# A change to a kernel

A Trainium2 kernel in raw Bass. Each change is traced through the code before it is run; then its result is given, and at the end why.

## The inputs

From the reference program:

~~~python
kernel_name = 'mk_lm_tower_d2_tok_ids768_r4_9cca65'
~~~

The reference program's inputs, by name, type and shape:

~~~text
x: int32 [4, 1024]
L0_tok_embed_matrix: float32 [50257, 192]
L0_attn_W_in: float32 [192, 384]
L0_attn_conv_w: float32 [192, 1, 3]
L0_attn_conv_b: float32 [192]
L0_attn_B: float32 [192, 8]
L0_attn_C: float32 [192, 8]
L0_attn_D: float32 [192]
L0_attn_W_out: float32 [192, 192]
L0_ffn_g1: float32 [192]
L0_ffn_b1: float32 [192]
L0_ffn_g2: float32 [192]
L0_ffn_b2: float32 [192]
L0_ffn_Wr: float32 [192]
L0_ffn_br: float32 []
L0_ffn_Wq: float32 [192, 192]
L0_ffn_bq: float32 [192]
L0_ffn_Wk: float32 [192, 192]
L0_ffn_bk: float32 [192]
L0_ffn_Wv: float32 [192, 192]
L0_ffn_bv: float32 [192]
L0_ffn_Wo: float32 [192, 192]
L0_ffn_bo: float32 [192]
L0_ffn_Wm: float32 [192, 192]
L0_ffn_bm: float32 [192]
L0_ffn_W1: float32 [192, 768]
L0_ffn_bf1: float32 [768]
L0_ffn_W2: float32 [768, 192]
L0_ffn_bf2: float32 [192]
L1_attn_w_attn: float32 [192, 576]
L1_attn_b_attn: float32 [576]
L1_attn_w_proj: float32 [192, 192]
L1_attn_b_proj: float32 [192]
L1_attn_w_mem: float32 [192, 384]
L1_attn_b_mem: float32 [384]
L1_attn_w_alpha: float32 [384, 192]
L1_attn_b_alpha: float32 [192]
L1_attn_memory_features: float32 [1, 100, 192]
L1_ffn_w1: float32 [768, 192]
L1_ffn_g1: float32 [192]
L1_ffn_w2: float32 [192, 768]
L1_ffn_g2: float32 [768]
~~~

## The kernel

This version passes the check below. Parts that the changes do not touch are left out, as marked.

~~~python
from contextlib import ExitStack
import concourse.bass as bass
from concourse import mybir
F32 = mybir.dt.float32
BF16 = mybir.dt.bfloat16
I32 = mybir.dt.int32
ALU = mybir.AluOpType
ACT = mybir.ActivationFunctionType
AX = mybir.AxisListType
P = 128
D = 192
CH = 96
NB = 4
L = 1024
T = L // P
# ... lines 16 to 24 stand in the diff
MSP = 104
NSEL = max(1, int(round(0.15 * L)))
QC = NSEL // 2
QP = 80
# ... lines 29 to 32 left out
K_PARTS = (0, 1, 0, 2, 0, 1)
KP = 6 * DH
NH = 2
STEPS = 5
# ... lines 37 to 43 stand in the diff
SUMS_AT = LAG - 1
MAX_AT = 6
VEC_LINKS = 193
def plan_units():
    first = [("max", 0, u) for u in range(SCORE_UNITS)]
    maxima = [("max", h, u) for h in range(1, H) for u in range(SCORE_UNITS)]
    steps = []
    for i in range(NSTEP):
        h, j = i // 10, i % 10
        count = 3 if i < 6 else MAX_PATTERN[j]
        units, maxima = maxima[:count], maxima[count:]
        if j == 9:
            units.append(("ctx", h, 0))
        if j == 4 and h > 0:
            units.append(("ctx", h - 1, 1))
        steps.append(units)
    assert not maxima
    return first, steps, [("ctx", H - 1, 1)]
FIRST_UNITS, STEP_UNITS, LAST_UNITS = plan_units()
# ... lines 63 to 76 stand in the diff
        def sb(name, shape, dt=F32):
            return ctx.enter_context(nc.sbuf_tensor(name, shape, dt))
        def pb(name, shape, dt=F32):
            return ctx.enter_context(nc.psum_tensor(name, shape, dt))
        def sem(name):
            return ctx.enter_context(nc.semaphore(name))
# ... lines 83 to 117 left out
        vm = sb("vm", [MS, H, VW])
        G = sb("G", [P, T, D])
        X = sb("X", [P, T, D])
        U = sb("U", [P, T, D])
        HP = sb("HP", [P, T, D])
        HS = sb("HS", [P, T, D])
        st = sb("st", [P, T, 6])
        mv = sb("mv", [P, T, 2])
# ... lines 126 to 132 stand in the diff
        XS = big[0:CH, 2052:2052 + 2 * L].rearrange("p (c n) -> p c n", c=2)
        CUM = big[0:CH, 4100:4100 + 2 * L].rearrange("p (c n) -> p c n", c=2)
        hid = big[:, 0:FC * L].rearrange("p (f n) -> p f n", f=FC)
        BT = big[0:CH, 0:2 * L].rearrange("p (c n) -> p c n", c=2)
        HG = big[:, 0:T * F].rearrange("p (t f) -> p t f", t=T)
        rawq = sb("rawq", [P, H * L // 2])
        QS = rawq[0:KP + 4, :].bitcast(BF16).rearrange("p (h n) -> p h n", h=H)
        Y1 = rawq[0:CH, 0:2 * L].rearrange("p (c n) -> p c n", c=2)
        Z = rawq[0:CH, 2 * L:4 * L].rearrange("p (c n) -> p c n", c=2)
        PSEL = rawq[:, 4 * L:4 * L + T * 2 * QP].rearrange("p (t n) -> p t n", t=T)
        KS = sb("KS", [KP + 4, H, L], BF16)
        QS0 = sb("QS0", [KP + 4, H, 2 * QP], BF16)
# ... lines 145 to 165 stand in the diff
        XQT = rawq[0:CH, 768:1792].bitcast(BF16).rearrange("p (c n) -> p c n", c=2)
        HQ = rawq[:, 2560:3328].bitcast(BF16)
        HQT = rawq[:, 1792:2560].bitcast(BF16).rearrange("p (t f) -> p t f", t=2)
        NTS = sb("NTS", [CH + 1, 2, 2 * QP])
        CX = sb("CX", [QP, 2, D])
        CXT = sb("CXT", [CH + 1, 2, 2 * QP])
        ATS = sb("ATS", [QP, 2, D])
# ... lines 173 to 175 left out
        rank = sb("rank", [P, T])
        notsel = sb("notsel", [P, T])
        junk = sb("junk", [P, L])
        junk2 = sb("junk2", [P, P])
# ... lines 180 to 189 stand in the diff
        qsc = sb("qsc", [P, T])
        qinv = sb("qinv", [P, T])
        gsc = sb("gsc", [P, T])
        ss = sb("ss", [P, T])
        wsum = sb("wsum", [P, 2])
        memt = junk[0:CH + 1, 0:2 * MS].rearrange("p (c n) -> p c n", c=2)
        memn = junk[0:MS, 2 * P:2 * P + D]
        splm = srow[0:CH, 0:3 * MSP].bitcast(BF16).rearrange("p (a c n) -> p a c n", a=3, c=2)
        ST = [pb("ST0", [P, 2 * HALF]), pb("ST1", [P, 2 * HALF])]
        S = [pb("S0", [P, HALF]), pb("S1", [P, HALF])]
        PV = pb("PV", [P, HALF])
        MT = pb("MT", [P, 2 * HALF], BF16)
        MTf = MT[:, :].bitcast(F32)
        ring4 = [ST[0][:, 0:HALF], ST[0][:, HALF:2 * HALF], ST[1][:, 0:HALF], ST[1][:, HALF:2 * HALF]]
        O = [PV[:, :], MTf]
        scr_k = nc.dram_tensor("scr_k", (3, D, L), BF16, kind="Internal").ap()
        scr_q = nc.dram_tensor("scr_q", (3, D, L), BF16, kind="Internal").ap()
        scr_q0 = nc.dram_tensor("scr_q0", (3, D, 2 * QP), BF16, kind="Internal").ap()
# ... lines 208 to 214 stand in the diff
        s = {n: sem("s_" + n) for n in names}
        block = ctx.enter_context(nc.Block())
        ovw = out.rearrange("b (t p) d -> b p t d", p=P)
        def cm(w, p=CH):
            return w.rearrange("(c p) n -> p c n", p=p)
        def stack(scr, c, part):
            return scr[part, c * CH:(c + 1) * CH, :].rearrange("(h p) n -> p h n", p=DH)
# ... lines 222 to 226 left out
        def _(sp):
            n = [0]
            def load(dst, src):
                sp.dma_start(dst, src, allow_slow_non_contiguous=True).then_inc(s["loaded"], 16)
# ... lines 231 to 260 left out
            for c in range(2):
                for j in range(6):
                    sp.dma_start(ksm[DH * j:DH * j + DH, 6 * c:6 * c + 6, :], stack(scr_m, c, K_PARTS[j])).then_inc(s["mr"], 16)
            def restack(b, src, scr, dst, parts, group, kw, kr, uses, use):
                for c in range(2):
                    sp.wait_ge(s["lo"], b * 14 + group + 2 * c + 2)
                    sp.dma_start(scr[:, c * CH:(c + 1) * CH, :].rearrange("a r n -> r a n"), src[:, :, c, :]).then_inc(s[kw[c]], 16)
                for c in range(2):
                    sp.wait_ge(s[kw[c]], (b * uses + use + 1) * 16)
                    for j in range(6):
                        sp.dma_start(dst[DH * j:DH * j + DH, 6 * c:6 * c + 6, :], stack(scr, c, parts[j])).then_inc(s[kr[c]], 16)
            with sp.Fori(0, NB) as b:
                restack(b, spl, scr_k, KS, K_PARTS, 0, ("kw0", "kw1"), ("kr0", "kr1"), 2, 0)
                sp.wait_ge(s["lo"], b * 14 + 6)
# ... lines 275 to 277 left out
                for c in range(2):
                    for j in range(6):
                        sp.dma_start(QS0[DH * j:DH * j + DH, 6 * c:6 * c + 6, :], stack(scr_q0, c, Q_PARTS[j])).then_inc(s["q0r"], 16)
                for c in range(2):
                    for src, scr, count, w in ((spl, scr_k, 8, ("kw0", "kw1")), (splq, scr_q, 10, ("qw0", "qw1"))):
                        sp.wait_ge(s["lo"], b * 14 + count + 4 * c)
                        sp.dma_start(scr[:, c * CH:(c + 1) * CH, :].rearrange("a r n -> r a n"), src[:, :, c, :]).then_inc(s[w[c]], 16)
                    for scr, dst, parts, w, count, rd in ((scr_k, KS, K_PARTS, ("kw0", "kw1"), b * 32 + 32, ("kr0", "kr1")),
                                                          (scr_q, QS, Q_PARTS, ("qw0", "qw1"), b * 16 + 16, ("qr0", "qr1"))):
                        sp.wait_ge(s[w[c]], count)
                        for j in range(6):
                            sp.dma_start(dst[DH * j:DH * j + DH, 6 * c:6 * c + 6, :], stack(scr, c, parts[j])).then_inc(s[rd[c]], 16)
        LOADED = loads[0] * 16
        @block.gpsimd
        def _(g):
            k = [0]
            def link(ins):
                k[0] += 1
                ins.then_inc(s["plink"], 1)
                g.wait_ge(s["plink"], k[0])
# ... lines 298 to 325 left out
            def inverse_deviation(b, n, second=None):
# ... lines 327 to 335 left out
                g.tensor_tensor(rnn[:], rnn[:], rn[:], ALU.mult).then_inc(s["rstd"], 1)
            for b in range(NB):
                if b == 0:
                    g.wait_ge(s["tokens"], 16)
                else:
                    g.wait_ge(s["h1"], b * 4)
                for t in range(T):
                    g.indirect_dma_start(G[:, t, :], None, A["L0_tok_embed_matrix"][:],
# ... lines 344 to 358 stand in the diff
                rsqrt(rn[:], tp[:], RMS_EPS).then_inc(s["hrms"], 1)
        @block.tensor
        def _(pe):
            pe.wait_ge(s["consts"], 12)
            pe.wait_ge(s["filled"], 3)
            pe.wait_ge(s["loaded"], LOADED)
            for c in range(2):
                nc.tensor.transpose(S[0][0:CH, c * P:c * P + MS], memn[:, c * CH:(c + 1) * CH], ident[0:MS, 0:MS]).then_inc(s["pp"], 1)
# ... lines 367 to 377 left out
            nc.tensor.matmul(PV[:, 1:2], ones[0:CH, :], wsum[0:CH, 1:2], start=True, stop=True).then_inc(s["pp"], 1)
# ... lines 379 to 406 left out
            def project(b, group, w, off, src, width, spans, chunks=(0, 1)):
                i = group
                for m in chunks:
                    for j in range(spans):
                        if i >= 4:
                            pe.wait_ge(s["resid"], b * 14 + i - 3)
                        for c in range(2):
                            r = CH + c
                            ins = nc.tensor.matmul(ring4[i % 4][0:CH, 0:width], w[0:r, c, off + m * CH:off + (m + 1) * CH],
                                                   src[0:r, c, j * width:(j + 1) * width], start=c == 0, stop=c == 1)
                        ins.then_inc(s["proj"], 1)
                        i += 1
            def values(b, use, w, off):
# ... lines 420 to 426 stand in the diff
                            ins = nc.tensor.matmul(O[i % 2][:, (t % 2) * D:(t % 2 + 1) * D], XT[0:r, c, t * P:(t + 1) * P],
                                                   w[0:r, c, off:off + D], start=c == 0, stop=c == 1)
                    ins.then_inc(s["vproj"], 1)
            with pe.Fori(0, NB) as b:
                turn(b, 0, X, "xnorm", (8, 1, 2))
# ... lines 432 to 458 left out
                for t in range(T):
                    if t == 0:
                        pe.wait_ge(s["resid"], b * 14 + 4)
# ... lines 462 to 483 left out
                def units0(h, us):
                    for u in us:
                        n = 4 * h + u
                        pe.wait_ge(s["reduced"], b * NUNITS + n + 1)
                        nc.tensor.matmul(S[n % 2][0:QP, :], QS0[0:KP, h, (u // 2) * QP:(u // 2 + 1) * QP],
                                         KS[0:KP, h, (u % 2) * HALF:(u % 2 + 1) * HALF], start=True, stop=True).then_inc(s["units"], 1)
                def maxrow0(h):
                    pe.wait_ge(s["rowmax"], b * 24 + h + 1)
                    pe.wait_ge(s["mcopied"], b * 24 + h + 1)
                    for q in range(2):
                        ins = nc.tensor.transpose(MT[KP:KP + 2, q * QP:(q + 1) * QP], nms[0:QP, h % 2, q, 0, :], identb[0:QP, 0:QP])
                    ins.then_inc(s["mturned"], 1)
                def exps0(h):
                    pe.wait_ge(s["mcopied"], b * 24 + h + 2)
                    for i in range(3):
                        n = 3 * h + i
                        pe.wait_ge(s["ex0"], b * 36 + n + 1)
                        for kt in range(3 * i, min(3 * i + 3, T)):
                            ins = nc.tensor.matmul(ring4[n % 4][:, (kt - 3 * i) * 2 * QP:(kt - 3 * i + 1) * 2 * QP], KS[0:KP + 2, h, kt * P:(kt + 1) * P],
# ... lines 503 to 516 stand in the diff
                pe.wait_ge(s["vcopied"], b * 8 + 4)
                pe.wait_ge(s["resid"], b * 14 + 6)
                units0(0, range(4))
                units0(1, range(2))
                maxrow0(0)
                units0(1, range(2, 4))
                for h in range(H):
# ... lines 524 to 535 left out
                pe.wait_ge(s["acc0"], b * 2 + 2)
# ... lines 537 to 539 left out
                ins.then_inc(s["ctxr"], 1)
                pe.wait_ge(s["ctxn"], b * 1 + 1)
# ... lines 542 to 590 left out
                def unit(what):
                    n = UNIT_AT[what]
                    kind, h, u = what
                    if kind == "ctx":
                        pe.wait_ge(s["accout"], b * 2 * H + 2 * h + u + 1)
                    pe.wait_ge(s["reduced"], b * NUNITS + n + 1)
                    if kind == "ctx":
                        for t in range(4):
                            ins = nc.tensor.transpose(S[n % 2][:, t * P:(t + 1) * P], acc_out[:, u, t * P:(t + 1) * P], ident[:])
                    elif u < 16:
                        ins = nc.tensor.matmul(S[n % 2][:, :], QS[0:KP, h, (u // 2) * P:(u // 2 + 1) * P], KS[0:KP, h, (u % 2) * HALF:(u % 2 + 1) * HALF],
                                               start=True, stop=True)
                    else:
                        for t in range(4):
                            qt = 4 * (u - 16) + t
                            ins = nc.tensor.matmul(S[n % 2][:, t * MSP:t * MSP + MS], QS[0:KP, h, qt * P:(qt + 1) * P], ksm[0:KP, h, 0:MS], start=True, stop=True)
                    ins.then_inc(s["units"], 1)
                def maxrow(h):
                    pe.wait_ge(s["rowmax"], b * 24 + 12 + h + 1)
                    pe.wait_ge(s["mcopied"], b * 24 + 12 + h + 1)
                    for t in range(T):
                        ins = nc.tensor.transpose(MT[KP:KP + 4, t * P:(t + 1) * P], nms[:, h % 2, t, :, :].rearrange("p a c -> p (a c)"), identb[:])
                    ins.then_inc(s["mturned"], 1)
                def scores(i):
                    h, half, k = i // 10, i // 5 % 2, i % 5
                    pe.wait_ge(s["exps"], b * NSTEP + i + 1)
                    if i % 10 == 0:
                        pe.wait_ge(s["mcopied"], b * 24 + 12 + h + 2)
                    queries = QS[0:KP + 4, h, half * HALF:(half + 1) * HALF]
                    if k < 4:
                        for kt in (2 * k, 2 * k + 1):
                            ins = nc.tensor.matmul(ST[i % 2][:, (kt % 2) * HALF:(kt % 2 + 1) * HALF], KS[0:KP + 4, h, kt * P:(kt + 1) * P], queries, start=True, stop=True)
                    else:
# ... lines 624 to 644 stand in the diff
                pe.wait_ge(s["vcopied"], b * 8 + 8)
                pe.wait_ge(s["mr"], 192)
                pe.wait_ge(s["resid"], b * 14 + 14)
                for what in FIRST_UNITS:
                    unit(what)
                maxrow(0)
                for i in range(NSTEP):
# ... lines 652 to 655 left out
                    units = STEP_UNITS[i]
# ... lines 657 to 731 left out
        def _(act):
            A_ = nc.scalar.activation
            act.wait_ge(s["consts"], 12)
            act.wait_ge(s["filled"], 3)
            act.wait_ge(s["pp"], 2)
            A_(memt[0:CH, :, :], S[0][0:CH, 0:2 * P].rearrange("p (c n) -> p c n", c=2)[:, :, 0:MS], ACT.Copy).then_inc(s["pa"], 1)
            act.wait_ge(s["pp"], 3)
            A_(splm[:, 0, :, 0:MS], S[1][0:CH, 0:2 * P].rearrange("p (c n) -> p c n", c=2)[:, :, 0:MS], ACT.Copy).then_inc(s["hi"], 1)
            act.wait_ge(s["pp"], 4)
            A_(vm[:, :, 0:DH], ST[0][0:MS, 0:D].rearrange("p (h d) -> p h d", h=H), ACT.Copy).then_inc(s["pa"], 1)
            act.wait_ge(s["pd"], 1)
            A_(splm[:, 1, :, 0:MS], R1[:, 0, 0:2 * MSP].rearrange("p (c n) -> p c n", c=2)[:, :, 0:MS], ACT.Copy).then_inc(s["pa"], 1)
# ... lines 744 to 747 left out
            A_(wb2[:, 3:6, :], ST[0][:, HALF:2 * HALF].bitcast(BF16)[:, 0:3 * D].rearrange("p (f d) -> p f d", f=3), ACT.Copy).then_inc(s["evac"], 2)
# ... lines 749 to 758 left out
            def cut(b, group, pieces, width):
                def mid(i):
                    dst, m, j = pieces[i - group]
                    act.wait_ge(s["resid"], b * 14 + i + 1)
                    A_(dst[:, 1, m, j * width:(j + 1) * width], R1[:, i % 2, 0:width], ACT.Copy).then_inc(s["mid"], 1)
                for i in range(group, group + len(pieces)):
                    dst, m, j = pieces[i - group]
                    act.wait_ge(s["proj"], b * 14 + i + 1)
                    A_(dst[:, 0, m, j * width:(j + 1) * width], ring4[i % 4][0:CH, 0:width], ACT.Copy).then_inc(s["hi"], 1)
# ... lines 768 to 785 stand in the diff
                for i in range(8):
                    m, half = i // 2, i % 2
                    act.wait_ge(s["inproj"], b * 8 + i + 1)
                    if m < 2:
                        A_(XC[:, m, 2 + half * HALF:2 + (half + 1) * HALF], ring4[i % 4][0:CH, :], ACT.Copy).then_inc(s["inproj_out"], 1)
                    else:
                        A_(Z[:, m - 2, half * HALF:(half + 1) * HALF], ring4[i % 4][0:CH, :], ACT.Silu).then_inc(s["inproj_out"], 1)
                for c in range(2):
                    act.wait_ge(s["conv"], b * 2 + c + 1)
                    A_(XS[:, c, :], Y1[:, c, :], ACT.Silu).then_inc(s["silu"], 1)
                evac(b, 1, XT, 2, 3)
                act.wait_ge(s["logit"], b + 1)
                A_(sc1[:], PV[:, 0:T], ACT.Exp, scale=-1.0).then_inc(s["expz"], 1)
                cut(b, 0, PIECES_K0, HALF)
                act.wait_ge(s["srow_turned"], b + 1)
                A_(srow[:], ST[0][:, :], ACT.Copy).then_inc(s["srow_copied"], 1)
                act.wait_ge(s["gathersel"], b + 1)
# ... lines 803 to 809 stand in the diff
                def sums0(g):
                    act.wait_ge(s["pv0"], b * H + (g + 1) * H // 2 + 2)
                    A_(acc0[:, g, :], PV[:, 0:3 * 2 * QP], ACT.Copy).then_inc(s["acc0"], 1)
                mcopy0(0)
                for h in range(H):
                    for i in range(3):
                        n = 3 * h + i
# ... lines 817 to 825 stand in the diff
                    if h == H // 2:
                        sums0(0)
                sums0(1)
                act.wait_ge(s["ctxt"], b + 1)
                A_(CXT[0:CH, :, :], ST[0][0:CH, 0:4 * QP].rearrange("p (c n) -> p c n", c=2), ACT.Copy).then_inc(s["ctxtc"], 1)
                act.wait_ge(s["att"], b + 1)
                A_(ATS[:, :, :], ST[1][0:QP, 0:2 * D].rearrange("p (q d) -> p q d", q=2), ACT.Copy).then_inc(s["atts"], 1)
                evac(b, 2, XT, 4, 5)
                for i in range(12):
                    act.wait_ge(s["hidden"], b * 12 + i + 1)
                    A_(hid[:, i % FC, (i // FC) * HALF:(i // FC + 1) * HALF], ring4[i % 4], ACT.Gelu).then_inc(s["gelu"], 1)
                evac(b, 3, XT)
# ... lines 838 to 844 stand in the diff
                        act.wait_ge(s["units"], b * NUNITS + UNIT_AT["ctx", (j - 2) // 2, j % 2] + 1)
                    A_(acc_out[:, j % 2, :], PV[:, :], ACT.Copy).then_inc(s["accout"], 1)
                act.wait_ge(s["qw0"], b * 16 + 16)
                act.wait_ge(s["qw1"], b * 16 + 16)
                for i in range(NSTEP):
                    h, k = i // 10, i % STEPS
# ... lines 851 to 866 stand in the diff
                for i in range(4):
                    act.wait_ge(s["alpha"], b * 4 + i + 1)
                    if i >= 2:
                        act.wait_ge(s["fusedx"], b * 4 + i - 1)
                    A_(e2[:, i % 2, :, :], O[i % 2][:, 0:2 * D].rearrange("p (t d) -> p t d", t=2), ACT.Exp, scale=-1.0).then_inc(s["alphae"], 1)
                evac(b, 6, XT)
                for i in range(4):
                    half, c = i // 2, i % 2
                    act.wait_ge(s["qturned"], b * 4 + i + 1)
                    A_(XQT[:, c, half * HALF:(half + 1) * HALF], S[i % 2][0:CH, :].bitcast(BF16)[:, 0:HALF], ACT.Copy).then_inc(s["qcopied"], 1)
                for t in range(T):
                    act.wait_ge(s["bhid"], b * 8 + t + 1)
                    A_(HG[:, t, :], ST[t % 2][:, 0:F], ACT.Gelu, scale=gsc[:, t:t + 1]).then_inc(s["bgelu"], 1)
# ... lines 880 to 882 left out
                    A_(junk[:, 0:F], HG[:, t, :], ACT.Square, accum_out=ss[:, t:t + 1]).then_inc(s["hss"], 1)
                for t in range(T):
# ... lines 885 to 887 left out
                    A_(HQT[:, t % 2, :], S[t % 2][:, :].bitcast(BF16)[:, 0:F], ACT.Copy).then_inc(s["hcopied"], 1)
# ... lines 889 to 892 left out
        def _(ve):
            v = nc.vector
            k = [0]
            at = {"b": None, "base": 0}
            def link(ins):
                k[0] += 1
                ins.then_inc(s["vlink"], 1)
                if at["b"] is None:
                    ve.wait_ge(s["vlink"], k[0])
                else:
                    ve.wait_ge(s["vlink"], at["b"] * VEC_LINKS + at["base"] + k[0])
            v.memset(nmp[:], 0.0).then_inc(s["reduced"], 2)
            v.memset(nms[:].rearrange("p a t c d -> p (a t c d)"), 0.0).then_inc(s["mcopied"], 1)
            v.memset(rec[:], 0.0).then_inc(s["ex0"], 4)
            v.memset(e2[:, 0, 0, 0:8], 0.0).then_inc(s["exps"], 2)
            v.memset(e2[:, 0, 0, 8:16], 0.0).then_inc(s["pv"], RING)
# ... lines 909 to 915 stand in the diff
            v.memset(ksm[KP:KP + 2, :, :], 0.0).then_inc(s["filled"], 1)
            ve.wait_ge(s["filled"], 3)
            ve.wait_ge(s["consts"], 12)
            ve.wait_ge(s["loaded"], LOADED)
            link(v.memset(PV[:, :], 0.0))
            link(v.tensor_tensor(bmat[:], bmat[:], cmat[:], ALU.mult))
            link(v.tensor_reduce(cols[:, :, 6], bmat[:], AX.X, ALU.add))
            ve.wait_ge(s["hi"], 1)
            kmem = S[1][0:CH, 0:2 * P].rearrange("p (c n) -> p c n", c=2)[:, :, 0:MS]
            res = R1[:, 0, 0:2 * MSP].rearrange("p (c n) -> p c n", c=2)[:, :, 0:MS]
            v.tensor_tensor(res, kmem, splm[:, 0, :, 0:MS], ALU.subtract).then_inc(s["pd"], 1)
            ve.wait_ge(s["pa"], 3)
            v.tensor_tensor(splm[:, 2, :, 0:MS], res, splm[:, 1, :, 0:MS], ALU.subtract).then_inc(s["pd"], 1)
            w1, w2 = X[:, 0:FC, :], HG[0:CH, 0:2, :]
            v.tensor_reduce(wsum[:, 0:1], w1, AX.XY, ALU.add, apply_absolute_value=True)
            v.tensor_reduce(wsum[0:CH, 1:2], w2, AX.XY, ALU.add, apply_absolute_value=True).then_inc(s["pd"], 1)
# ... lines 932 to 956 left out
            def cut(b, group, pieces, width):
                def low(i):
                    dst, m, j = pieces[i - group]
                    ve.wait_ge(s["mid"], b * 14 + i + 1)
                    v.tensor_tensor(dst[:, 2, m, j * width:(j + 1) * width], R1[:, i % 2, 0:width], dst[:, 1, m, j * width:(j + 1) * width],
                                    ALU.subtract).then_inc(s["lo"], 1)
                for i in range(group, group + len(pieces)):
                    dst, m, j = pieces[i - group]
                    ve.wait_ge(s["hi"], b * 14 + i + 2)
                    if i >= 2:
                        ve.wait_ge(s["lo"], b * 14 + i - 1)
                    v.tensor_tensor(R1[:, i % 2, 0:width], ring4[i % 4][0:CH, 0:width], dst[:, 0, m, j * width:(j + 1) * width],
                                    ALU.subtract).then_inc(s["resid"], 1)
# ... lines 970 to 990 stand in the diff
                stats(b, 0, G)
                normalise(0, G, rn)
                for c in range(2):
# ... lines 994 to 996 left out
                    link(v.tensor_scalar(Y1[:, c, :], XC[:, c, 2:L + 2], convw[:, c, 2:3], cols[:, c, 0:1], ALU.mult, ALU.add))
                    link(v.scalar_tensor_tensor(out=Y1[:, c, :], in0=XC[:, c, 1:L + 1], scalar=convw[:, c, 1:2], in1=Y1[:, c, :], op0=ALU.mult, op1=ALU.add))
                    v.scalar_tensor_tensor(out=Y1[:, c, :], in0=XC[:, c, 0:L], scalar=convw[:, c, 0:1], in1=Y1[:, c, :], op0=ALU.mult, op1=ALU.add).then_inc(s["conv"], 1)
                for c in range(2):
# ... lines 1001 to 1006 left out
                    v.tensor_tensor(CUM[:, c, :], CUM[:, c, :], Z[:, c, :], ALU.mult).then_inc(s["gated"], 1)
                ve.wait_ge(s["stored"], b * 16 + 16)
                for i in range(4):
                    ve.wait_ge(s["outproj"], b * 4 + i + 1)
                    v.tensor_tensor(HS[:, 2 * i:2 * i + 2, :], O[i % 2][:, 0:2 * D].rearrange("p (t d) -> p t d", t=2), G[:, 2 * i:2 * i + 2, :], ALU.add).then_inc(s["h1"], 1)
# ... lines 1012 to 1018 left out
                v.reciprocal(sc[:], sc1[:]).then_inc(s["score"], 1)
# ... lines 1020 to 1029 left out
                v.tensor_tensor(rank[:], rank[:], cnt[:, 2, :], ALU.add).then_inc(s["picks"], 1)
# ... lines 1031 to 1036 left out
                for q in range(2):
                    ins = v.tensor_scalar(PT[0:QC, q, :], ST[0][0:QC, :], rowslot[0:QC, q:q + 1], None, ALU.is_equal)
                ins.then_inc(s["pt"], 1)
                ve.wait_ge(s["pooled"], b + 1)
                link(v.tensor_scalar(pool3[:, 0:1], ST[1][0:CH, 2:3], 1e-6, None, ALU.add))
                link(v.reciprocal(pool3[:, 1:2], pool3[:, 0:1]))
                link(v.tensor_scalar(pool3[:, 2:5], ST[1][0:CH, 0:3], pool3[:, 1:2], None, ALU.mult))
                link(v.tensor_tensor(pool3[:, 5:7], pool3[:, 2:4], cols[:, :, 2], ALU.mult))
# ... lines 1045 to 1052 stand in the diff
                    if n > 0:
                        ve.wait_ge(s["rowmax"], b * 24 + n)
                    link(v.tensor_reduce(nm[0:rows, 0:tiles, 0:1], nmp[0:rows, 0:tiles, :], AX.X, ALU.max, negate=True))
                    link(v.tensor_copy(nms[0:rows, h % 2, 0:tiles, 0:kinds, 0], nm[0:rows, 0:tiles, 0:kinds]))
                    v.tensor_tensor(nms[0:rows, h % 2, 0:tiles, 0:kinds, 1], nm[0:rows, 0:tiles, 0:kinds], nms[0:rows, h % 2, 0:tiles, 0:kinds, 0],
                                    ALU.subtract).then_inc(s["rowmax"], 1)
                for h in range(H):
                    for u in range(4):
                        n = 4 * h + u
                        ve.wait_ge(s["units"], b * NUNITS + n + 1)
                        v.tensor_reduce(nmp[0:QP, u // 2, u % 2:u % 2 + 1], S[n % 2][0:QP, :], AX.X, ALU.max).then_inc(s["reduced"], 1)
                    ve.wait_ge(s["reduced"], b * NUNITS + 4 * h + 6)
                    if h >= 2:
                        ve.wait_ge(s["mturned"], b * 24 + h - 1)
                    chain(h, h, QP, 2, 1)
# ... lines 1068 to 1079 stand in the diff
                    o = O[t % 2]
                    link(v.scalar_tensor_tensor(out=HP[:, t, :], in0=o[:, 0:D], scalar=notsel[:, t:t + 1], in1=U[:, t, :], op0=ALU.mult, op1=ALU.add))
                    v.tensor_tensor(HP[:, t, :], HP[:, t, :], o[:, D:2 * D], ALU.add).then_inc(s["merged"], 1)
                ve.wait_ge(s["merged"], b * 8 + 8)
                stats(b, 2, HP)
                normalise(2, HP, rn)
                link(v.tensor_tensor(HS[:], HS[:], HP[:], ALU.add))
                for i in range(4):
                    ve.wait_ge(s["ffn"], b * 4 + i + 1)
                    v.tensor_tensor(HS[:, 2 * i:2 * i + 2, :], O[i % 2][:, 0:2 * D].rearrange("p (t d) -> p t d", t=2), HS[:, 2 * i:2 * i + 2, :], ALU.add).then_inc(s["h2"], 1)
                ve.wait_ge(s["h2"], b * 4 + 4)
# ... lines 1091 to 1098 stand in the diff
                    ve.wait_ge(s["units"], b * NUNITS + n + 1)
                    if kind == "ctx":
                        if h or u:
# ... lines 1102 to 1112 stand in the diff
                        j = 4 * (u - 16)
                        if j == 0:
                            ve.wait_ge(s["rowmax"], b * 24 + H + h)
                        v.tensor_reduce(nm[:, j:j + 4, 1], S[n % 2][:, 0:4 * MSP].rearrange("p (t n) -> p t n", t=4)[:, :, 0:MS], AX.X, ALU.max,
                                        negate=True).then_inc(s["reduced"], 1)
                    if kind == "max" and u == SCORE_UNITS - 1:
# ... lines 1119 to 1141 stand in the diff
                    ve.wait_ge(s["alphae"], b * 4 + i + 1)
                    e = e2[:, i % 2, :, :]
                    a, a1, x = U[:, 2 * i:2 * i + 2, :], HP[:, 2 * i:2 * i + 2, :], X[:, 2 * i:2 * i + 2, :]
                    v.tensor_scalar(e, e, 1.0, None, ALU.add)
                    link(v.tensor_tensor(a, a, a1, ALU.subtract))
                    link(v.reciprocal(e, e))
                    link(v.tensor_tensor(a, a, e, ALU.mult))
                    v.tensor_tensor(x, a, a1, ALU.add).then_inc(s["fusedx"], 1)
                for i in range(4):
                    ve.wait_ge(s["fproj"], b * 4 + i + 1)
                    v.tensor_tensor(HS[:, 2 * i:2 * i + 2, :], O[i % 2][:, 0:2 * D].rearrange("p (t d) -> p t d", t=2), HS[:, 2 * i:2 * i + 2, :], ALU.add).then_inc(s["h3"], 1)
# ... lines 1153 to 1162 left out
                for t in range(T):
                    link(v.tensor_scalar(X[:, t, :], X[:, t, :], qsc[:, t:t + 1], MAGIC, ALU.mult, ALU.add))
                    v.tensor_scalar(XQ[:, t, :], X[:, t, :], MAGIC, None, ALU.subtract).then_inc(s["quant"], 1)
# ... lines 1166 to 1181 left out
                for t in range(T):
# ... lines 1183 to 1185 left out
                    v.tensor_scalar(HQ[:, (t % 2) * F:(t % 2 + 1) * F], HG[:, t, :], MAGIC, None, ALU.subtract).then_inc(s["hquant"], 1)
# ... lines 1187 to 1211 left out
~~~

## The check

Each version is built for the chip and then run in the instruction-level simulator with its race detector on. The run must end, and the outputs must be finite and agree with the reference within bounds. A version can fail by a data race, a semaphore race, a deadlock, NaN or inf, wrong values, a read of memory that it has not written, or a refusal by the build. The simulator fills memory that was never written with NaN and refuses most reads of bytes that still belong to an earlier tile. The race detector takes semaphore waits and drains, with what follows from them, as order. Queue order serves between TensorE's matmuls and transposes, except in the row-tile case below; on another engine it does not order a compute instruction's write after an earlier compute instruction's read, whatever the distance. It also counts as data races, when nothing orders them, two engines on one PSUM bank and 32-partition quadrant, reads included; two matmuls from different row tiles of one tiling mode into one bank and quadrant; and two Pool instructions in which different Q7 cores both read or both write the same 16 partitions, the cores being counted from each operand's start partition. A wait on an engine's compute instruction covers its earlier compute instructions. Most reads of SBUF or PSUM bytes last written under another tensor's name are refused, padding included.

## Change 1, to the kernel above

~~~diff
--- before.py
+++ after.py
@@ -16,9 +16,8 @@
 HALF = 512
 H = 12
 DH = D // H
-VP = 64
-VONE = 3 * DH
 VW = 32
+VP = 2 * VW
 F = 768
 FC = F // P
 MS = 100
@@ -37,7 +36,6 @@
 NSTEP = H * NH * STEPS
 LAG = 3
 RING = LAG + 1
-NCUT = H * NH * 4
 SCORE_UNITS = 18
 UNITS0 = 4 * H
 MAX_PATTERN = (2, 2, 3, 3, 1, 0, 3, 2, 2, 0)
@@ -63,14 +61,6 @@
 ALL_UNITS = FIRST_UNITS + sum(STEP_UNITS, []) + LAST_UNITS
 NUNITS = UNITS0 + len(ALL_UNITS)
 UNIT_AT = {u: UNITS0 + n for n, u in enumerate(ALL_UNITS)}
-def cut_of(i):
-    return i // STEPS * 4 + i % STEPS, i % STEPS < 3
-def step_of(cut):
-    return cut // 4 * STEPS + cut % 4
-def lows(i):
-    cut, pool = cut_of(i)
-    return ("plow", cut // 4 * 3 + cut % 4 + 1) if pool else ("vlow", cut // 4 + 1)
-LOWS = {"plow": NCUT * 3 // 4, "vlow": NCUT // 4}
 def build(nc, A, out):
     ctx = ExitStack()
     with ctx:
@@ -126,7 +116,7 @@
         rn = sb("rn", [P, T])
         rnn = sb("rnn", [P, T])
         tp = sb("tp", [P, T])
-        V = sb("V", [P, T, H, VP], BF16)
+        V = sb("V", [P, T, H, VW])
         XT = sb("XT", [CH + 1, 2, L])
         big = sb("big", [P, T * F + 4])
         XC = big[0:CH, 0:2 * (L + 2)].rearrange("p (c n) -> p c n", c=2)
@@ -145,21 +135,14 @@
         spl0 = sb("spl0", [CH, 3, 2, 2 * QP], BF16)
         acc_out = sb("acc_out", [P, 2, HALF])
         acc0 = acc_out[:, :, 0:3 * 2 * QP]
-        RV = acc_out[:, :, 0:2 * D]
         R1 = acc_out[0:CH, :, :]
         spl = sb("spl", [CH, 3, 2, L], BF16)
         splq = big[0:CH, 3 * L:6 * L].bitcast(BF16).rearrange("p (a c n) -> p a c n", a=3, c=2)
-        def weights(at, ring, width, dt):
-            n = ring * width * (2 if dt is F32 else 1) // 2
-            x = big[:, at:at + n]
-            return (x if dt is F32 else x.bitcast(BF16)).rearrange("p (r n) -> p r n", r=ring)
-        E = weights(0, 2, L, F32)
-        EH = weights(2 * L, RING, L, BF16)
-        EL = weights(2 * L + RING * L // 2, RING, L, BF16)
+        def weights(at, ring, width):
+            return big[:, at:at + ring * width].rearrange("p (r n) -> p r n", r=ring)
+        E = weights(0, RING, L)
         W0 = T * 2 * QP
-        E0 = weights(0, 2, W0, F32)
-        E0H = weights(2 * W0, 2, W0, BF16)
-        E0L = weights(3 * W0, 2, W0, BF16)
+        E0 = weights(0, 2, W0)
         srow = sb("srow", [P, L])
         PT = rawq[:, 0:2 * L].rearrange("p (q n) -> p q n", q=2)
         XQ = rawq[:, 0:768].bitcast(BF16).rearrange("p (t d) -> p t d", t=T)
@@ -180,10 +163,10 @@
         pool3 = sb("pool3", [CH, 8])
         nmp = sb("nmp", [P, T, 2])
         nm = sb("nm", [P, T, 2])
-        vsum = junk2[:, 0:4 * DH].rearrange("p (t d) -> p t d", t=4)
+        vsum = junk2[:, 0:4 * (DH + 1)].rearrange("p (t d) -> p t d", t=4)
         nms = sb("nms", [P, 2, T, 2, 2], BF16)
-        sum0 = HP[0:QP, 0:2, :].rearrange("p t d -> p (t d)")[:, 0:24 * DH].rearrange("p (n d) -> p n d", d=DH)
-        rec0 = HP[0:QP, 2, 0:24]
+        sum0 = HP[0:QP, 0:3, :].rearrange("p t d -> p (t d)")[:, 0:24 * (DH + 1)].rearrange("p (n d) -> p n d", d=DH + 1)
+        rec0 = HP[0:QP, 3, 0:24]
         rec = sb("rec", [P, 2 * T])
         e2 = rawq[:, 3328:3328 + 4 * D].rearrange("p (i t d) -> p i t d", i=2, t=2)
         amax = sb("amax", [P, T])
@@ -208,7 +191,7 @@
         scr_m = nc.dram_tensor("scr_m", (3, D, MSP), BF16, kind="Internal").ap()
         names = """loaded consts tokens gathered stats rstd xnorm turned evac inproj inproj_out conv silu
             gated outproj h1 logit expz score srow_turned srow_copied picks rank_turned pt gathersel nts
-            proj hi resid mid lo vproj vcopied units reduced rowmax mturned mcopied plow vlow low0 vhi vres vmid acc0 ctxr accout st0 ex0 pv0 ctx ctxn
+            proj hi resid mid lo vproj vcopied units reduced rowmax mturned mcopied acc0 ctxr accout st0 ex0 pv0 ctx ctxn
             ctxt ctxtc att atts pooled pooledv mixin mixed merged hidden gelu ffn h2 stile exps pv normed
             alpha alphae fusedx fproj h3 quant qturned qcopied bhid bgelu hss hrms hquant hturned hcopied
             bout outs stored vlink plink filled pp pa pd kw0 kw1 kr0 kr1 qw0 qw1 qr0 qr1 q0w q0r mw mr""".split()
@@ -344,15 +327,8 @@
                                          bass.IndirectOffsetOnAxis(ap=tok_i[:, b * T + t:b * T + t + 1], axis=0)).then_inc(s["gathered"], 16)
                 inverse_deviation(b, 0)
                 inverse_deviation(b, 1, LN_EPS)
-                for h in range(H):
-                    g.wait_ge(s["ex0"], b * 36 + 3 * h + 3 + 4)
-                    g.tensor_tensor(E0L[:, h % 2, :], E0[:, h % 2, :], E0H[:, h % 2, :], ALU.subtract).then_inc(s["low0"], 1)
                 inverse_deviation(b, 2)
                 inverse_deviation(b, 3)
-                for i in range(NSTEP):
-                    if i % STEPS < 3:
-                        g.wait_ge(s["exps"], b * NSTEP + i + 3)
-                        g.tensor_tensor(EL[:, i % RING, :], E[:, cut_of(i)[0] % 2, :], EH[:, i % RING, :], ALU.subtract).then_inc(s["plow"], 1)
                 inverse_deviation(b, 4, RMS_EPS)
                 g.wait_ge(s["hss"], b * 8 + 8)
                 link(g.tensor_scalar(tp[:], ss[:], 1.0 / F, None, ALU.mult))
@@ -420,7 +396,7 @@
                 for i in range(4):
                     n = 4 * use + i
                     if i >= 2:
-                        pe.wait_ge(s["vres"], b * 8 + n - 1)
+                        pe.wait_ge(s["vcopied"], b * 8 + n - 1)
                     for t in (2 * i, 2 * i + 1):
                         for c in range(2):
                             r = CH + c
@@ -503,14 +479,14 @@
                                                    QS0[0:KP + 2, h, :], start=True, stop=True)
                         ins.then_inc(s["st0"], 1)
                 def pv0(h):
-                    pe.wait_ge(s["low0"], b * H + h + 1)
+                    pe.wait_ge(s["ex0"], b * 36 + 3 * h + 3 + 4)
                     if h == H // 2:
                         pe.wait_ge(s["acc0"], b * 2 + 1)
-                    o = PV[h // 3 % 2 * VP:(h // 3 % 2 + 1) * VP, (h % 3) * 2 * QP:(h % 3 + 1) * 2 * QP]
+                    base = h // 3 % 2 * VP
                     for kt in range(T):
-                        for part in (E0H, E0L):
-                            ins = nc.tensor.matmul(o, V[:, kt, h, :], part[:, h % 2, kt * 2 * QP:(kt + 1) * 2 * QP],
-                                                   start=kt == 0 and part is E0H, stop=kt == T - 1 and part is E0L)
+                        at = base + kt % 2 * VW
+                        ins = nc.tensor.matmul(PV[at:at + VW, (h % 3) * 2 * QP:(h % 3 + 1) * 2 * QP], V[:, kt, h, :],
+                                               E0[:, h % 2, kt * 2 * QP:(kt + 1) * 2 * QP], start=kt < 2, stop=kt >= T - 2)
                     ins.then_inc(s["pv0"], 1)
                 pe.wait_ge(s["q0r"], b * 192 + 192)
                 pe.wait_ge(s["kr0"], b * 192 + 96)
@@ -624,21 +600,18 @@
                         ins = nc.tensor.matmul(ST[i % 2][0:MS, 0:HALF], ksm[0:KP + 4, h, 0:MS], queries, start=True, stop=True)
                     ins.then_inc(s["stile"], 1)
                 def weigh(i):
-                    h, k = i // 10, i % STEPS
-                    if k < 4:
-                        which, count = lows(i)
-                        pe.wait_ge(s[which], b * LOWS[which] + count)
-                    else:
-                        pe.wait_ge(s["exps"], b * NSTEP + i + 3)
+                    k = i % STEPS
+                    h = i // 10
+                    pe.wait_ge(s["exps"], b * NSTEP + i + 3)
                     if k == 0 and i:
                         pe.wait_ge(s["accout"], b * 2 * H + i // STEPS)
                     if k < 4:
                         for kt in (2 * k, 2 * k + 1):
-                            for part in (EH, EL):
-                                ins = nc.tensor.matmul(PV[0:VP, :], V[:, kt, h, :], part[:, i % RING, (kt % 2) * HALF:(kt % 2 + 1) * HALF],
-                                                       start=kt == 0 and part is EH, stop=kt == T - 1 and part is EL)
+                            at = kt % 2 * VW
+                            ins = nc.tensor.matmul(PV[at:at + VW, :], V[:, kt, h, :], E[:, i % RING, (kt % 2) * HALF:(kt % 2 + 1) * HALF],
+                                                   start=kt < 2, stop=kt >= T - 2)
                     else:
-                        ins = nc.tensor.matmul(PV[VP:VP + VW, :], vm[:, h, :], EH[0:MS, i % RING, :].bitcast(F32), start=True, stop=True)
+                        ins = nc.tensor.matmul(PV[VP:VP + VW, :], vm[:, h, :], E[0:MS, i % RING, 0:HALF], start=True, stop=True)
                     ins.then_inc(s["pv"], 1)
                 pe.wait_ge(s["kr0"], b * 192 + 192)
                 pe.wait_ge(s["qr0"], b * 96 + 96)
@@ -768,18 +741,10 @@
                     if i > group:
                         mid(i - 1)
                 mid(group + len(pieces) - 1)
-            def vcut(b, use):
-                def heads(x):
-                    return x.rearrange("p (t h d) -> p t h d", t=2, h=H)
-                def mid(i):
-                    act.wait_ge(s["vres"], b * 8 + 4 * use + i + 1)
-                    A_(V[:, 2 * i:2 * i + 2, :, DH:2 * DH], heads(RV[:, i % 2, :]), ACT.Copy).then_inc(s["vmid"], 1)
+            def vcopy(b, use):
                 for i in range(4):
                     act.wait_ge(s["vproj"], b * 8 + 4 * use + i + 1)
-                    A_(V[:, 2 * i:2 * i + 2, :, 0:DH], heads(O[i % 2][:, 0:2 * D]), ACT.Copy).then_inc(s["vhi"], 1)
-                    if i:
-                        mid(i - 1)
-                mid(3)
+                    A_(V[:, 2 * i:2 * i + 2, :, 0:DH], O[i % 2][:, 0:2 * D].rearrange("p (t h d) -> p t h d", t=2, h=H), ACT.Copy).then_inc(s["vcopied"], 1)
             act.wait_ge(s["mw"], 32)
             with act.Fori(0, NB) as b:
                 evac(b, 0, XT)
@@ -803,7 +768,7 @@
                 for c in range(2):
                     A_(NTS[0:CH, c, :], S[0][0:CH, c * 2 * QP:(c + 1) * 2 * QP], ACT.Identity, scale=cols[:, c, 2:3], bias=cols[:, c, 3:4]).then_inc(s["nts"], 1)
                 cut(b, 4, PIECES_Q0, 2 * QP)
-                vcut(b, 0)
+                vcopy(b, 0)
                 def mcopy0(h):
                     act.wait_ge(s["mturned"], b * 24 + h + 1)
                     A_(QS0[KP:KP + 2, h, :], MT[KP:KP + 2, 0:2 * QP], ACT.Copy).then_inc(s["mcopied"], 1)
@@ -817,9 +782,6 @@
                         w = (3 if i < 2 else 2) * 2 * QP
                         act.wait_ge(s["st0"], b * 36 + n + 1)
                         act.wait_ge(s["pv0"], b * H + h + 1)
-                        if h >= 2:
-                            act.wait_ge(s["low0"], b * H + h - 1)
-                        A_(E0H[:, h % 2, i * 6 * QP:i * 6 * QP + w], ring4[n % 4][:, 0:w], ACT.Exp, scale=float(DH) ** -0.5)
                         A_(E0[:, h % 2, i * 6 * QP:i * 6 * QP + w], ring4[n % 4][:, 0:w], ACT.Exp, scale=float(DH) ** -0.5).then_inc(s["ex0"], 1)
                     if h + 1 < H:
                         mcopy0(h + 1)
@@ -838,7 +800,7 @@
                 act.wait_ge(s["kw0"], (b * 2 + 1) * 16)
                 act.wait_ge(s["kw1"], (b * 2 + 1) * 16)
                 cut(b, 6, PIECES_1, HALF)
-                vcut(b, 1)
+                vcopy(b, 1)
                 def out_sums(j):
                     act.wait_ge(s["pv"], b * NSTEP + STEPS * (j + 1) + RING)
                     if j >= 2:
@@ -851,16 +813,11 @@
                     act.wait_ge(s["stile"], b * NSTEP + i + 1)
                     act.wait_ge(s["pv"], b * NSTEP + i + 1)
                     if k < 4:
-                        A_(EH[:, i % RING, :], ST[i % 2][:, :], ACT.Exp)
+                        A_(E[:, i % RING, :], ST[i % 2][:, :], ACT.Exp).then_inc(s["exps"], 1)
                         if k == SUMS_AT and i > STEPS:
                             out_sums(i // STEPS - 1)
-                        cut = cut_of(i)[0]
-                        if cut >= 2:
-                            which, count = lows(step_of(cut - 2))
-                            act.wait_ge(s[which], b * LOWS[which] + count)
-                        A_(E[:, cut % 2, :], ST[i % 2][:, :], ACT.Exp).then_inc(s["exps"], 1)
                     else:
-                        A_(EH[0:MS, i % RING, :].bitcast(F32), ST[i % 2][0:MS, 0:HALF], ACT.Exp).then_inc(s["exps"], 1)
+                        A_(E[0:MS, i % RING, 0:HALF], ST[i % 2][0:MS, 0:HALF], ACT.Exp).then_inc(s["exps"], 1)
                 out_sums(2 * H - 1)
                 evac(b, 4, XT)
                 evac(b, 5, BT)
@@ -909,7 +866,7 @@
             v.memset(e2[:, 0, 0, 16:24], 0.0).then_inc(s["pv0"], 2)
             v.memset(CX[:, 0, 0:8], 0.0).then_inc(s["stored"], 16)
             link(v.memset(V[:], 0.0))
-            v.memset(V[:, :, :, VONE:VONE + 1], 1.0).then_inc(s["filled"], 1)
+            v.memset(V[:, :, :, DH:DH + 1], 1.0).then_inc(s["filled"], 1)
             link(v.memset(KS[KP:KP + 4, :, :], 0.0))
             v.memset(KS[KP:KP + 2, :, :], 1.0).then_inc(s["filled"], 1)
             link(v.memset(ksm[KP:KP + 4, :, :], 1.0))
@@ -970,21 +927,6 @@
                     if i > group:
                         low(i - 1)
                 low(group + len(pieces) - 1)
-            def vcut(b, use):
-                def heads(x):
-                    return x.rearrange("p (t h d) -> p t h d", t=2, h=H)
-                def low(i):
-                    ve.wait_ge(s["vmid"], b * 8 + 4 * use + i + 1)
-                    v.tensor_tensor(V[:, 2 * i:2 * i + 2, :, 2 * DH:3 * DH], heads(RV[:, i % 2, :]), V[:, 2 * i:2 * i + 2, :, DH:2 * DH],
-                                    ALU.subtract).then_inc(s["vcopied"], 1)
-                for i in range(4):
-                    ve.wait_ge(s["vhi"], b * 8 + 4 * use + i + 1)
-                    if i >= 2:
-                        ve.wait_ge(s["vcopied"], b * 8 + 4 * use + i - 1)
-                    v.tensor_tensor(heads(RV[:, i % 2, :]), heads(O[i % 2][:, 0:2 * D]), V[:, 2 * i:2 * i + 2, :, 0:DH], ALU.subtract).then_inc(s["vres"], 1)
-                    if i:
-                        low(i - 1)
-                low(3)
             with ve.Fori(0, NB) as b:
                 at["b"] = b
                 ve.wait_ge(s["gathered"], b * 128 + 128)
@@ -1045,8 +987,7 @@
                 for c in range(2):
                     link(v.scalar_tensor_tensor(out=pool3[:, 5 + c:6 + c], in0=cols[:, c, 3:4], scalar=pool3[:, 4:5], in1=pool3[:, 5 + c:6 + c], op0=ALU.mult, op1=ALU.add))
                 cut(b, 4, PIECES_Q0, 2 * QP)
-                ve.wait_ge(s["lo"], b * 14 + 6)
-                vcut(b, 0)
+                ve.wait_ge(s["vproj"], b * 8 + 4)
                 for c in range(2):
                     v.scalar_tensor_tensor(out=XT[0:CH, c, :], in0=srow[0:CH, :], scalar=pool3[:, 5 + c:6 + c], in1=XT[0:CH, c, :], op0=ALU.mult, op1=ALU.add).then_inc(s["mixin"], 1)
                 def chain(h, n, rows, tiles, kinds):
@@ -1068,12 +1009,12 @@
                 ve.wait_ge(s["ctxr"], b + 1)
                 for n0, n1 in ((0, 8), (8, 12)):
                     src = ST[n0 // 8][0:QP, 0:(n1 - n0) * P].rearrange("p (n d) -> p n d", d=VP)
-                    link(v.reciprocal(rec0[:, 2 * n0:2 * n1], src[:, :, VONE]))
-                    link(v.tensor_reduce(sum0[:, 2 * n0:2 * n1, :], src[:, :, 0:3 * DH].rearrange("p n (a d) -> p n d a", a=3), AX.X, ALU.add))
+                    link(v.tensor_reduce(sum0[:, 2 * n0:2 * n1, :], src.rearrange("p n (a d) -> p n d a", a=2)[:, :, 0:DH + 1, :], AX.X, ALU.add))
+                    link(v.reciprocal(rec0[:, 2 * n0:2 * n1], sum0[:, 2 * n0:2 * n1, DH]))
                 for n in range(12):
                     g, j, q = n // 6, n // 2 % 3, n % 2
                     dst = CX[:, q, :].rearrange("p (g a j d) -> p g a j d", g=2, a=2, j=3)[:, g, :, j, :]
-                    ins = v.tensor_tensor(dst, sum0[:, 2 * n:2 * n + 2, :], rec0[:, 2 * n:2 * n + 2].unsqueeze(2).to_broadcast([QP, 2, DH]), ALU.mult)
+                    ins = v.tensor_tensor(dst, sum0[:, 2 * n:2 * n + 2, 0:DH], rec0[:, 2 * n:2 * n + 2].unsqueeze(2).to_broadcast([QP, 2, DH]), ALU.mult)
                 ins.then_inc(s["ctxn"], 1)
                 for t in range(T):
                     ve.wait_ge(s["mixed"], b * 8 + t + 1)
@@ -1091,8 +1032,6 @@
                 stats(b, 3, HS)
                 normalise(3, HS, rn)
                 cut(b, 6, PIECES_1, HALF)
-                ve.wait_ge(s["lo"], b * 14 + 14)
-                vcut(b, 1)
                 def unit(what):
                     n = UNIT_AT[what]
                     kind, h, u = what
@@ -1102,11 +1041,11 @@
                             last = UNIT_AT["ctx", h - 1 + u, 1 - u]
                             ve.wait_ge(s["reduced"], b * NUNITS + last + 3)
                         src = S[n % 2][:, :].rearrange("p (t d) -> p t d", t=4)
-                        inv = rec[:, 0:8].rearrange("p (t a) -> p t a", t=4)
-                        link(v.reciprocal(inv, src[:, :, VONE:VP + DH + 1:VP + DH - VONE]))
-                        link(v.tensor_reduce(vsum, src[:, :, 0:3 * DH].rearrange("p t (a d) -> p t d a", a=3), AX.X, ALU.add))
-                        v.tensor_tensor(U[:, 4 * u:4 * u + 4, h * DH:(h + 1) * DH], vsum, inv[:, :, 0:1].to_broadcast([P, 4, DH]), ALU.mult)
-                        v.tensor_tensor(HP[:, 4 * u:4 * u + 4, h * DH:(h + 1) * DH], src[:, :, VP:VP + DH], inv[:, :, 1:2].to_broadcast([P, 4, DH]), ALU.mult).then_inc(s["reduced"], 1)
+                        link(v.tensor_reduce(vsum, src[:, :, 0:VP].rearrange("p t (a d) -> p t d a", a=2)[:, :, 0:DH + 1, :], AX.X, ALU.add))
+                        v.reciprocal(rec[:, 4:8], src[:, :, VP + DH])
+                        link(v.reciprocal(rec[:, 0:4], vsum[:, :, DH]))
+                        v.tensor_tensor(HP[:, 4 * u:4 * u + 4, h * DH:(h + 1) * DH], src[:, :, VP:VP + DH], rec[:, 4:8].unsqueeze(2).to_broadcast([P, 4, DH]), ALU.mult)
+                        v.tensor_tensor(U[:, 4 * u:4 * u + 4, h * DH:(h + 1) * DH], vsum[:, :, 0:DH], rec[:, 0:4].unsqueeze(2).to_broadcast([P, 4, DH]), ALU.mult).then_inc(s["reduced"], 1)
                     elif u < 16:
                         v.tensor_reduce(nmp[:, u // 2, u % 2:u % 2 + 1], S[n % 2][:, :], AX.X, ALU.max).then_inc(s["reduced"], 1)
                     else:
@@ -1119,23 +1058,17 @@
                         ve.wait_ge(s["reduced"], b * NUNITS + n + 3)
                         ve.wait_ge(s["mturned"], b * 24 + 12 + max(h - 1, 0))
                         chain(h, H + h, P, T, 2)
-                def low(i):
-                    ve.wait_ge(s["exps"], b * NSTEP + i + 3)
-                    v.tensor_tensor(EL[:, i % RING, :], E[:, cut_of(i)[0] % 2, :], EH[:, i % RING, :], ALU.subtract).then_inc(s["vlow"], 1)
                 def mcopy(h):
                     ve.wait_ge(s["mturned"], b * 24 + 12 + h + 1)
                     v.tensor_copy(QS[KP:KP + 4, h, :], MT[KP:KP + 4, :]).then_inc(s["mcopied"], 1)
                 for what in FIRST_UNITS:
                     unit(what)
                 mcopy(0)
-                for i in range(NSTEP + 2):
-                    if i < NSTEP:
-                        for what in STEP_UNITS[i]:
-                            unit(what)
+                for i in range(NSTEP):
+                    for what in STEP_UNITS[i]:
+                        unit(what)
                     if i % 10 == MAX_AT and i < NSTEP - 10:
                         mcopy(i // 10 + 1)
-                    if i % STEPS == 0 and i:
-                        low(i - 2)
                 unit(LAST_UNITS[0])
                 ve.wait_ge(s["reduced"], b * NUNITS + NUNITS + 2)
                 for i in range(4):
~~~

### Trace

1. Hunks in order.
- Constants: `VP = 2 * VW` (64, as before); `VONE`, `NCUT`, `cut_of`, `step_of`, `lows` and `LOWS` go.
- `V` becomes fp32 `[P, T, H, 32]`; `RV`, `EH`, `EL`, `E0H`, `E0L` go; `E` is a 4-slot fp32 ring in `big`; `E0` has 2 slots.
- `vsum` and `sum0` gain a 17th column; `rec0` moves to `HP` row 3.
- Semaphores plow, vlow, low0, vhi, vres, vmid go. Pool loses its two subtract loops.
- PE: `values` waits vcopied; `pv0` waits ex0; `weigh` waits exps; outputs alternate 32-partition column tiles of `PV`.
- ACT: `vcopy` replaces `vcut`; one Exp per tile. DVE: `vcut` and `low` go, the ones column moves to `DH`, a lo wait becomes a vproj wait, and the reductions are rewritten.

2. Space and aliasing. `V` per partition: 8·12·64·2 = 12288 B before, 8·12·32·4 = 12288 B now. `E` takes columns 0..4096 of `big` (6148 columns); `E0` takes 0..2560. `splq` occupies 3072..6144, so E slot 3 overlaps it. Could ACT overwrite `splq` before SP has stored it? `act.wait_ge(s["qw0"], b * 16 + 16)` and the qw1 wait stand before the NSTEP loop, so no. `E0` ends below 3072. All are views of one tensor, so no foreign-name read arises.

3. E0 ring. ACT waits `pv0 >= b*H + h + 1`, and pv0 starts at 2. At h=2 the value 3 means head 0 is finished, and slot 0 was last read by head 0. At h=11 the value 12 means heads 0..9 are finished, slot 1's last reader being head 9. Reader side: ex0 starts at 4, and `3*h + 3 + 4` means all three Exps of head h: h=0 needs 7, h=11 needs 40 = 4+36. The removed low0 wait protected only E0L, E0H and the Pool reader.

4. E ring. pv starts at 4; ACT waits i+1, so at i=4 weigh(0) is done, which was the last use of slot 0; at i=119 weigh(115) is done, slot 3. `weigh(i)` waits exps i+3 with exps starting at 2, hence i+1 Exps. The k=4 tile is written as `E[0:MS, i % RING, 0:HALF]` and read with exactly that slice.

5. Can the new order of exps and `out_sums` deadlock? At i=7, exps fires before `out_sums(0)`, which waits for pv = 5+4, that is weigh(0..4). Weigh(4)'s own wait needs only Exp 4. Weigh(5) waits accout 1, issued by ACT right after Exp 7. Exp 8 needs pv 9, again weigh(4). Lines 652 to 655 and 657 to 731 are left out, so the exact interleave is unseen; with `LAG` 3 no cycle appears, and exps arrives earlier than before.

6. Matmul placement. In `weigh`, kt 0 and 1 start at partitions 0 and 32, and kt 6 and 7 stop there. In `pv0`, base is 0 or 64, giving 0, 32, 64, 96: legal column tiles of 32. Two groups are open in one bank. Does one start flag clear the other's bits? The Trainium skill's PSUM page states that the clear covers the bank times only the quadrants written, and that groups in different quadrants are independent. Heads 0, 1, 2 share quadrants but use disjoint columns and run one after another, so a later clear harms no finished sum. K is 128 in all of these matmuls, so no row tiles differ. Both operands are fp32, as the `vm` matmul already has them. The memory part is rows 64..95.

7. PV rows 96..127 during `weigh`: `A_(acc_out[:, j % 2, :], PV[:, :]` reads them. They were initialised by `link(v.memset(PV[:, :], 0.0))` and later matmuls; after the transpose only 64..80 of the upper half is used. Head 6 in `pv0` waits acc0 before reusing quadrants 0 and 1, which keeps ACT's read apart.

8. Values. `values` writes O[i%2] after vcopied reaches n-1: n=2 waits 1, n=3 waits 2, n=6 waits 5, each the copy of n-2. PE's `vcopied >= b*8+4` and `+8` cover the V reads and the last O[1] read before `maxrow0` writes MT. V rewrite for use 1: `sums0(1)` earlier on ACT waits pv0 b*12+14, all 12 heads. For the next batch, `out_sums(23)` waits all weighs. Columns 17..31 hold zeros from the memset, column 16 ones; ACT waits filled 3.

9. Removed DVE waits. `lo >= b*14+6` is gone; mixin now writes XT after vproj b*8+4, and PE completes matmuls in order, so all projections reading XT are covered. Is `low(5)`'s read of R1 ordered before ACT writes acc0? SP keeps `sp.wait_ge(s["lo"], b * 14 + 6)`, then q0r releases PE, then pv0 releases ACT. For `low(13)`: lo, qw, ACT's own qw1 wait, `out_sums`. DVE's own rewrite of R1 at i=6 has the lo b*14+5 wait; at the next batch's i=0 many `link` waits intervene.

10. Link count. `VEC_LINKS = 193` must hold. `ctx` unit: two links before, two now (reduce, reciprocal of `rec[:, 0:4]`). The n0 loop: two before, two now. `vcut` had none. No drift.

11. `ctx` unit data. The reduce gives [P,4,17] over a=2: partitions 0..16 plus 32..48. `v.reciprocal(rec[:, 4:8], ...)` is unlinked; is its result read stale? The next reciprocal's link wait covers earlier instructions, and the HP multiply follows it. The next ctx rewrites `vsum` and `rec` after `reduced` last+3, whose increment sits on the U multiply, the last reader; the HP multiply's PSUM read precedes it. 4·17 = 68 fits in `junk2`'s 128.

12. `sum0`: 24·17 = 408 within 576; `rec0` is in row 3, disjoint. Reduce and reciprocal are both linked. The later write of `HP[:, t, :]` waits mixed, which follows PE's ctxn wait, so reads of rows 0..3 are ordered. Every new DVE instruction has at most one PSUM tensor input.

13. Pool. With the subtracts gone `inverse_deviation(b, 2)` is reached earlier. Its body is partly left out (327 to 335), so how it waits is unseen; nothing printed shows rn overwritten early.

14. Weighing. Numerically fp32 E times fp32 V replaces split bf16 sums, with no precision loss. The riskiest new access is the pair of interleaved groups in one PV bank, closed by `at = base + kt % 2 * VW` with `start=kt < 2`, one quadrant each. The ring reuse is closed by the pv and pv0 waits. The remaining risk is in unprinted lines. The forecast is a pass.

Verdict before the run: it passes the check (chance of passing: 88 in 100).

### Result

The version passed the check. It also gave the right result on a Trainium2 chip.

## Why change 1 passed

A near version failed with a data race:

~~~text
RaceCondition: Single-core race (core 0)
WRITE(XT) without proper synchronization with prior op READ(XT) which is PE instruction #183, but this WRITE is only synchronized with PE instructions through #182.
Prior Instruction I-821 :  PE Matmult out=[dt.float32@PV_set:[[512, 128], [1, 192]]] in=[dt.float32@wv_set:[[384, 96], [1, 192]], dt.float32@XT_set:[[2048, 96], [1, 128]]] start_tensor_calc=True stop_tensor_calc=False tile_size=(128, 128) tile_position=(0, 0) 
[cut]
~~~

From that version to this one:

~~~diff
--- before.py
+++ after.py
@@ -988,4 +988,5 @@
                     link(v.scalar_tensor_tensor(out=pool3[:, 5 + c:6 + c], in0=cols[:, c, 3:4], scalar=pool3[:, 4:5], in1=pool3[:, 5 + c:6 + c], op0=ALU.mult, op1=ALU.add))
                 cut(b, 4, PIECES_Q0, 2 * QP)
+                ve.wait_ge(s["vproj"], b * 8 + 4)
                 for c in range(2):
                     v.scalar_tensor_tensor(out=XT[0:CH, c, :], in0=srow[0:CH, :], scalar=pool3[:, 5 + c:6 + c], in1=XT[0:CH, c, :], op0=ALU.mult, op1=ALU.add).then_inc(s["mixin"], 1)
~~~

The delicate place is the DVE rewrite of `XT` with `.then_inc(s["mixin"], 1)`. The first value projection reads `XT[0:r, c, t * P:(t + 1) * P]` on TensorE. In the earlier kernel, `vcut(b, 0)` stood before that write. Its last wait on `vhi` followed ACT's copy, which followed the last `vproj`, so all 16 projection matmuls were done. Removing `vcut` removes this chain, and `vcopy` leaves nothing on DVE.

The near version differs by one line, `ve.wait_ge(s["vproj"], b * 8 + 4)`. Its message names the WRITE of `XT` against PE instruction #183, I-821, a matmul with `wv_set` and `XT_set` as inputs and `PV_set` as output. DVE was ordered only through #182, likely by way of the `hi` waits in `cut(b, 4, PIECES_Q0, 2 * QP)`, which follow the `proj` increments.

The line restores the order. `vproj` rises once per four matmuls, four times per use, so `b * 8 + 4` marks the end of use 0 in batch b. The check's rule that a wait on an engine's compute instruction covers its earlier compute instructions brings in the other matmuls; the Trainium skill's TensorE page likewise says that matmuls complete in program order. The version passed the simulator and separately gave the right result on a chip.

The trace in hindsight. The forecast was right. Step 9 closed the real risk: the new `vproj` wait covers every projection that reads `XT`. Step 14 nevertheless ranked the two groups in one `PV` bank as riskiest.

Step 3 says the low0 wait "protected only E0L, E0H and the Pool reader". ACT never writes `E0L`; the wait guarded Pool's reads of `E0` and `E0H`. Step 6 says "K is 128 in all of these matmuls"; the `vm` matmul in `weigh` contracts over `MS`, 100 rows, which gives no row-tile conflict here.

Steps 5 and 13 leaned on left-out lines: the PE step loop and the body of `inverse_deviation`. The pass settles both doubts for this check, and the `VEC_LINKS` count of step 10 as well.

To carry over. When a change moves work off an engine and deletes its block, list what that block's waits ordered for the engine's next writes. Here the DVE write of `XT` needed its own wait on the TensorE reads once `vcut` was gone.
